# Regrouping of the interaction (gram) units per chunk in the DLRM tower kernel

A Trainium2 kernel in raw Bass, reviewed for correctness before it was run.

## The reference

~~~python
import numpy as np
import jax
import jax.numpy as jnp
def _softmax(x, axis=-1):
    return jax.nn.softmax(x, axis=axis)
def _gelu(x):
    return jax.nn.gelu(x, approximate=True)
def _silu(x):
    return jax.nn.silu(x)
def _sigmoid(x):
    return jax.nn.sigmoid(x)
def _layernorm(x, axis=-1, eps=1e-05):
    m = jnp.mean(x, axis=axis, keepdims=True)
    v = jnp.var(x, axis=axis, keepdims=True)
    return (x - m) / jnp.sqrt(v + eps)
def _scatter_add(tgt, idx, src, axis=0):
    return tgt.at[idx].add(src)
def _segment_sum(src, seg, n):
    return jax.ops.segment_sum(src, seg, n)
kernel_name = 'mk_dlrm_tower_d1_rec_r8_e1ff2c'
def setup_inputs(seed: int=0):
    np.random.seed(seed)
    _w = jnp.asarray
    def _rec_inputs():
        import jax
        import jax.numpy as jnp
        _tk = jax.random.key(seed)
        ids = jnp.stack([jax.random.randint(jax.random.fold_in(_tk, 200 + f), (512,), 0, v, jnp.int32) for f, v in enumerate([125000, 12500, 1000, 1000, 1250, 1250, 12500, 12500, 1250, 12500, 1000, 1000, 1000, 12500, 1000, 1000, 1250, 1000, 12500, 1250, 1000, 1000, 1250, 12500, 12500, 1000, 1000])], axis=1)
        tbl_0 = 0.05 * jax.random.normal(jax.random.fold_in(_tk, 500 + 0), (125000, 128), jnp.float32)
        tbl_1 = 0.05 * jax.random.normal(jax.random.fold_in(_tk, 500 + 1), (12500, 128), jnp.float32)
        tbl_2 = 0.05 * jax.random.normal(jax.random.fold_in(_tk, 500 + 2), (1000, 128), jnp.float32)
        tbl_3 = 0.05 * jax.random.normal(jax.random.fold_in(_tk, 500 + 3), (1000, 128), jnp.float32)
        tbl_4 = 0.05 * jax.random.normal(jax.random.fold_in(_tk, 500 + 4), (1250, 128), jnp.float32)
        tbl_5 = 0.05 * jax.random.normal(jax.random.fold_in(_tk, 500 + 5), (1250, 128), jnp.float32)
        tbl_6 = 0.05 * jax.random.normal(jax.random.fold_in(_tk, 500 + 6), (12500, 128), jnp.float32)
        tbl_7 = 0.05 * jax.random.normal(jax.random.fold_in(_tk, 500 + 7), (12500, 128), jnp.float32)
        tbl_8 = 0.05 * jax.random.normal(jax.random.fold_in(_tk, 500 + 8), (1250, 128), jnp.float32)
        tbl_9 = 0.05 * jax.random.normal(jax.random.fold_in(_tk, 500 + 9), (12500, 128), jnp.float32)
        tbl_10 = 0.05 * jax.random.normal(jax.random.fold_in(_tk, 500 + 10), (1000, 128), jnp.float32)
        tbl_11 = 0.05 * jax.random.normal(jax.random.fold_in(_tk, 500 + 11), (1000, 128), jnp.float32)
        tbl_12 = 0.05 * jax.random.normal(jax.random.fold_in(_tk, 500 + 12), (1000, 128), jnp.float32)
        tbl_13 = 0.05 * jax.random.normal(jax.random.fold_in(_tk, 500 + 13), (12500, 128), jnp.float32)
        tbl_14 = 0.05 * jax.random.normal(jax.random.fold_in(_tk, 500 + 14), (1000, 128), jnp.float32)
        tbl_15 = 0.05 * jax.random.normal(jax.random.fold_in(_tk, 500 + 15), (1000, 128), jnp.float32)
        tbl_16 = 0.05 * jax.random.normal(jax.random.fold_in(_tk, 500 + 16), (1250, 128), jnp.float32)
        tbl_17 = 0.05 * jax.random.normal(jax.random.fold_in(_tk, 500 + 17), (1000, 128), jnp.float32)
        tbl_18 = 0.05 * jax.random.normal(jax.random.fold_in(_tk, 500 + 18), (12500, 128), jnp.float32)
        tbl_19 = 0.05 * jax.random.normal(jax.random.fold_in(_tk, 500 + 19), (1250, 128), jnp.float32)
        tbl_20 = 0.05 * jax.random.normal(jax.random.fold_in(_tk, 500 + 20), (1000, 128), jnp.float32)
        tbl_21 = 0.05 * jax.random.normal(jax.random.fold_in(_tk, 500 + 21), (1000, 128), jnp.float32)
        tbl_22 = 0.05 * jax.random.normal(jax.random.fold_in(_tk, 500 + 22), (1250, 128), jnp.float32)
        tbl_23 = 0.05 * jax.random.normal(jax.random.fold_in(_tk, 500 + 23), (12500, 128), jnp.float32)
        tbl_24 = 0.05 * jax.random.normal(jax.random.fold_in(_tk, 500 + 24), (12500, 128), jnp.float32)
        tbl_25 = 0.05 * jax.random.normal(jax.random.fold_in(_tk, 500 + 25), (1000, 128), jnp.float32)
        tbl_26 = 0.05 * jax.random.normal(jax.random.fold_in(_tk, 500 + 26), (1000, 128), jnp.float32)
        _rk = jax.random.fold_in(_tk, 7)
        r_bottom_mlp_out = 4.13588e-05 + 0.999923 * jax.random.normal(jax.random.fold_in(_rk, 101), (512, 128), jnp.float32)
        W_top1 = 0.0405887 * jax.random.normal(jax.random.fold_in(_tk, 801), (607, 512), jnp.float32)
        W_top2 = 0.0441942 * jax.random.normal(jax.random.fold_in(_tk, 802), (512, 256), jnp.float32)
        W_top3 = 0.0625 * jax.random.normal(jax.random.fold_in(_tk, 803), (256, 1), jnp.float32)
        b_top1 = jnp.zeros((512,), jnp.float32)
        b_top2 = jnp.zeros((256,), jnp.float32)
        return (r_bottom_mlp_out, ids, tbl_0, tbl_1, tbl_2, tbl_3, tbl_4, tbl_5, tbl_6, tbl_7, tbl_8, tbl_9, tbl_10, tbl_11, tbl_12, tbl_13, tbl_14, tbl_15, tbl_16, tbl_17, tbl_18, tbl_19, tbl_20, tbl_21, tbl_22, tbl_23, tbl_24, tbl_25, tbl_26, W_top1, b_top1, W_top2, b_top2, W_top3)
    r_bottom_mlp_out, ids, tbl_0, tbl_1, tbl_2, tbl_3, tbl_4, tbl_5, tbl_6, tbl_7, tbl_8, tbl_9, tbl_10, tbl_11, tbl_12, tbl_13, tbl_14, tbl_15, tbl_16, tbl_17, tbl_18, tbl_19, tbl_20, tbl_21, tbl_22, tbl_23, tbl_24, tbl_25, tbl_26, W_top1, b_top1, W_top2, b_top2, W_top3 = _rec_inputs()
    def _L0_rec_setup():
        import jax, jax.numpy as jnp
        import numpy as np
        NUM_FEATURES = 27
        def _tril_indices(F):
            idx = []
            for i in range(F):
                for j in range(i):
                    idx.append(i * F + j)
            return np.asarray(idx, dtype=np.int32)
        TRIL_IDX = _tril_indices(NUM_FEATURES)
        key = jax.random.key(seed)
        k1, k2 = jax.random.split(key)
        B, F, D = (8192, NUM_FEATURES, 128)
        features = jax.random.normal(k1, (B, F, D), dtype=jnp.float32)
        bottom_mlp_out = jax.random.normal(k2, (B, D), dtype=jnp.float32)
        return {'features': features, 'bottom_mlp_out': bottom_mlp_out}
    _L0_rec_all = _L0_rec_setup()
    _L0_rec_in = {k: v for k, v in _L0_rec_all.items() if k in ()}
    del _L0_rec_all
    return {'r_bottom_mlp_out': r_bottom_mlp_out, 'ids': ids, 'tbl_0': tbl_0, 'tbl_1': tbl_1, 'tbl_2': tbl_2, 'tbl_3': tbl_3, 'tbl_4': tbl_4, 'tbl_5': tbl_5, 'tbl_6': tbl_6, 'tbl_7': tbl_7, 'tbl_8': tbl_8, 'tbl_9': tbl_9, 'tbl_10': tbl_10, 'tbl_11': tbl_11, 'tbl_12': tbl_12, 'tbl_13': tbl_13, 'tbl_14': tbl_14, 'tbl_15': tbl_15, 'tbl_16': tbl_16, 'tbl_17': tbl_17, 'tbl_18': tbl_18, 'tbl_19': tbl_19, 'tbl_20': tbl_20, 'tbl_21': tbl_21, 'tbl_22': tbl_22, 'tbl_23': tbl_23, 'tbl_24': tbl_24, 'tbl_25': tbl_25, 'tbl_26': tbl_26, 'W_top1': W_top1, 'b_top1': b_top1, 'W_top2': W_top2, 'b_top2': b_top2, 'W_top3': W_top3}
def reference(r_bottom_mlp_out, ids, tbl_0, tbl_1, tbl_2, tbl_3, tbl_4, tbl_5, tbl_6, tbl_7, tbl_8, tbl_9, tbl_10, tbl_11, tbl_12, tbl_13, tbl_14, tbl_15, tbl_16, tbl_17, tbl_18, tbl_19, tbl_20, tbl_21, tbl_22, tbl_23, tbl_24, tbl_25, tbl_26, W_top1, b_top1, W_top2, b_top2, W_top3):
    import jax
    import jax.numpy as jnp
    def _L0_rec_ref(features, bottom_mlp_out):
        import jax, jax.numpy as jnp
        import numpy as np
        NUM_FEATURES = 27
        def _tril_indices(F):
            idx = []
            for i in range(F):
                for j in range(i):
                    idx.append(i * F + j)
            return np.asarray(idx, dtype=np.int32)
        TRIL_IDX = _tril_indices(NUM_FEATURES)
        B = features.shape[0]
        F = features.shape[1]
        interactions = jnp.einsum('bfd,bgd->bfg', features, features)
        interactions = interactions.reshape(B, F * F)
        x = interactions[:, TRIL_IDX]
        return jnp.concatenate([bottom_mlp_out, x], axis=1)
    e = jnp.stack([tbl_0[ids[:, 0]], tbl_1[ids[:, 1]], tbl_2[ids[:, 2]], tbl_3[ids[:, 3]], tbl_4[ids[:, 4]], tbl_5[ids[:, 5]], tbl_6[ids[:, 6]], tbl_7[ids[:, 7]], tbl_8[ids[:, 8]], tbl_9[ids[:, 9]], tbl_10[ids[:, 10]], tbl_11[ids[:, 11]], tbl_12[ids[:, 12]], tbl_13[ids[:, 13]], tbl_14[ids[:, 14]], tbl_15[ids[:, 15]], tbl_16[ids[:, 16]], tbl_17[ids[:, 17]], tbl_18[ids[:, 18]], tbl_19[ids[:, 19]], tbl_20[ids[:, 20]], tbl_21[ids[:, 21]], tbl_22[ids[:, 22]], tbl_23[ids[:, 23]], tbl_24[ids[:, 24]], tbl_25[ids[:, 25]], tbl_26[ids[:, 26]]], axis=1)
    z = _L0_rec_ref(e, r_bottom_mlp_out)
    z = z.reshape(z.shape[0], -1)
    h = jnp.concatenate([z, r_bottom_mlp_out], axis=1)
    h = jnp.maximum(h @ W_top1 + b_top1, 0.0)
    h = jnp.maximum(h @ W_top2 + b_top2, 0.0)
    y = h @ W_top3
    return y
_drawn_inputs = setup_inputs
def setup_inputs(seed=0):
    import zlib
    import numpy as np
    out = dict(_drawn_inputs(seed))
    spreads = {'b_top1': (0.0, 0.1), 'b_top2': (0.0, 0.1)}
    factors = {'tbl_0': 4.702,
     'tbl_1': 5.223,
     'tbl_2': 4.407,
     'tbl_3': 4.161,
     'tbl_4': 4.783,
     'tbl_5': 4.168,
     'tbl_6': 4.796,
     'tbl_7': 3.91,
     'tbl_8': 4.563,
     'tbl_9': 5.006,
     'tbl_10': 4.309,
     'tbl_11': 4.538,
     'tbl_12': 4.241,
     'tbl_13': 4.299,
     'tbl_14': 4.73,
     'tbl_15': 4.951,
     'tbl_16': 4.781,
     'tbl_17': 5.113,
     'tbl_18': 4.228,
     'tbl_19': 4.802,
     'tbl_20': 4.243,
     'tbl_21': 4.925,
     'tbl_22': 4.71,
     'tbl_23': 4.868,
     'tbl_24': 4.291,
     'tbl_25': 4.907,
     'tbl_26': 4.431}
    for name, (base, spread) in spreads.items():
        noise = np.random.default_rng([zlib.crc32(name.encode()), seed]).standard_normal(out[name].shape)
        drawn = base * np.exp(spread * noise) if base else spread * noise
        out[name] = jnp.asarray(drawn.astype(out[name].dtype))
    for name, factor in factors.items():
        out[name] = (out[name] * factor).astype(out[name].dtype)
    return out
~~~

## The kernel before

This version passed the check below.

~~~python
from contextlib import ExitStack
from itertools import combinations
import concourse.bass as bass
from concourse import mybir
F32 = mybir.dt.float32
F16 = mybir.dt.float16
I16 = mybir.dt.int16
F32R = mybir.dt.float32r
I32 = mybir.dt.int32
ALU = mybir.AluOpType
ACT = mybir.ActivationFunctionType
P = 128
QUAD = 32
PER_GRAM = P // QUAD
N_ONE_HOT = 9
N_LATE = 2
LATE_FROM = 2
WARM_UP = (20, 14)
TABLE_RING = 5
TABLE_K = 8
ACT_BLOCKS = (1, 2)
LOW_PARTS = 4
IN_FLIGHT = 2
ONE_HOT_ROWS = 2048
SIDE = 2
TOGETHER = 1
def pair_slots(feat):
    cols = feat - 1
    tiles = 3
    extra = cols - 2 * tiles * PER_GRAM
    short = [extra + 1 + tiles * (PER_GRAM - 1 - r) for r in range(PER_GRAM)]
    long = [cols + 1 - tiles * (PER_GRAM - r) for r in range(PER_GRAM)]
    free_row = [min(long[r] + tiles - 1, QUAD - 1 - (short[r] + tiles - 1)) for r in range(PER_GRAM)]
    free_row[-1] = QUAD - (short[-1] + tiles - 1)
    extra_row = free_row[-1] - extra
    assert extra >= 0 and cols < QUAD
    for r in range(PER_GRAM):
        assert free_row[r] >= long[r] + tiles - 1 and free_row[r] + short[r] + tiles - 1 <= QUAD - (r < PER_GRAM - 1)
    assert extra_row >= long[-1] + extra - 1
    return tiles, extra, short, long, free_row, extra_row
def plan_tables(vocab):
    least = min(vocab)
    small = [f for f in range(len(vocab)) if vocab[f] == least and least % TABLE_K == 0 and least < ONE_HOT_ROWS]
    def runs_without(one_hot):
        runs = []
        for f in range(len(vocab)):
            if f in one_hot:
                continue
            if runs and runs[-1][-1] == f - 1 and len(runs[-1]) < 4:
                runs[-1].append(f)
            else:
                runs.append([f])
        return runs
    choices = [(fs, late) for fs in combinations(small, N_ONE_HOT)
               for late in combinations([f for f in small if f not in fs], N_LATE)]
    one_hot, late = min(choices, key=lambda c: len(runs_without(c[0])) + len(runs_without(c[0] + c[1])))
    return one_hot, late, runs_without(one_hot), runs_without(one_hot + late)
def dlrm_tower_kernel(nc, bottom_t, ids, ids_t, tables, w1_ab, w1_tiles, w2, b2, w3, out):
    B, FEAT = ids.shape
    D = bottom_t.shape[0]
    N1, N2 = w2.shape
    CHUNKS = B // P
    COLS = FEAT - 1
    TILES, EXTRA, SHORT, LONG, FREE_ROW, EXTRA_ROW = pair_slots(FEAT)
    STAGE = EXTRA + TILES
    GROUPS = P // PER_GRAM
    GSTEP = QUAD * TOGETHER
    PER_BANK = 512 // GSTEP
    BANKS = 4
    GRAM_ROWS = QUAD * (TOGETHER - 1) + COLS
    K1 = N1 // P
    BANK = 512
    one_hot, late, early_runs, late_runs = plan_tables([t.shape[0] for t in tables])
    loaded = one_hot + late
    N_ALL = len(loaded)
    LATE_COL = LATE_FROM * P
    act_blocks = [ACT_BLOCKS[n % 2] * (n < N_ONE_HOT) for n in range(N_ALL)]
    ACT_HOT_BY = [sum(act_blocks[:n + 1]) for n in range(N_ALL)]
    DVE_HOT_BY = [(n + 1) * TABLE_K - ACT_HOT_BY[n] for n in range(N_ALL)]
    LAST = CHUNKS - 1
    sizes = [[16, 16]] * LAST + [[8, 8, 8, 8]]
    gram_units, banks_used = [], 0
    for c in range(CHUNKS):
        for u, n in enumerate(sizes[c]):
            gram_units.append((c, sum(sizes[c][:u]), n, banks_used % BANKS * PER_BANK))
            banks_used += -(-n // PER_BANK)
    UNITS_BY = [sum(len(sizes[b]) for b in range(c + 1)) for c in range(CHUNKS)]
    runs = [list(early_runs if c < LATE_FROM else late_runs) for c in range(CHUNKS)]
    end_run = runs[LAST].pop()
    runs[LAST] += [end_run[:-1], end_run[-1:]]
    RUNS = [len(runs[c]) for c in range(CHUNKS)]
    LATE_RUNS = [2 * (c == LAST) for c in range(CHUNKS)]
    BETWEEN = [3, 2, 0]
    AFTER_DENSE1 = UNITS_BY[LAST] - 2
    EARLY_RUNS = min(N_ONE_HOT - 1, RUNS[0])
    DVE_LATER = max(N_ONE_HOT - 4, 0)
    slot = {f: i for i, f in enumerate(f for run in runs[0] for f in run)}
    TBL_ROWS = tables[one_hot[0]].shape[0]
    TP = TBL_ROWS // TABLE_K
    TP16 = TP // 16 * 16
    pt_order = [(c, i) for c in range(CHUNKS) for i in range(RUNS[c])]
    with ExitStack() as ctx:
        def sb(name, shape, dt=F32):
            return ctx.enter_context(nc.sbuf_tensor(name, shape, dt))
        def ps(name, shape):
            return ctx.enter_context(nc.psum_tensor(name, shape, F32))
        def sem(name):
            return ctx.enter_context(nc.semaphore(name))
        ids_sb = sb("ids_sb", [P, CHUNKS * FEAT], I32)
        ids_b = sb("ids_b", [P, TABLE_RING, B], I16)
        row_i = sb("row_i", [P, TABLE_K], I32)
        row_f = sb("row_f", [P, TABLE_K])
        tbl = sb("tbl", [P, TABLE_RING, TABLE_K, D])
        high = sb("high", [P, 2, TABLE_K, D], F32R)
        low = sb("low", [P, 2, TABLE_K, D], F32R)
        hot = sb("hot", [P, 2, TABLE_K, B], F32R)
        away = sb("away", [P, B])
        rows = sb("rows", [P, 2, len(slot), D])
        ET = sb("ET", [P, CHUNKS, P // SIDE, QUAD, SIDE])
        Z = sb("Z", [P, 2, 2 * STAGE, P])
        W1Z = sb("W1Z", [P, TILES, N1])
        W1A_B = sb("W1A_B", [P, 2, N1])
        W1AB = sb("W1AB", [P, N1])
        W2S = sb("W2S", [P, K1, N2])
        W3S = sb("W3S", [P, N2])
        b2_sb = sb("b2_sb", [P, N2])
        ident = sb("ident", [P, P])
        ones = sb("ones", [1, P])
        warm = sb("warm", [P, P], F16)
        botT = sb("botT", [P, CHUNKS, P])
        H1T = sb("H1T", [P, K1, P])
        H2 = sb("H2", [P, N2])
        prod = sb("prod", [P, N2])
        y = sb("y", [P, CHUNKS])
        pT = [ps(f"pT{i}", [P, BANK]) for i in range(2)]
        pG = ps("pG", [P, BANKS * PER_BANK * GSTEP])
        pH = ps("pH", [P, K1 * P])
        pF = ps("pF", [P, N2])
        spare_use = (LAST, RUNS[LAST] - 2)
        pH_last = pT[pt_order.index(spare_use) % 2]
        ids_in = sem("ids_in")
        tbl_in = [sem(f"tbl_in_{n}") for n in range(N_ALL)]
        ids_b_in = [sem(f"ids_b_in_{n}") for n in range(N_ALL)]
        bot_in = sem("bot_in")
        w1ab_in = sem("w1ab_in")
        weights_in = sem("weights_in")
        w1z_in = sem("w1z_in")
        rows_in = [[sem(f"rows_in_{c}_{i}") for i in range(RUNS[c])] for c in range(CHUNKS)]
        ident_zero = sem("ident_zero")
        ident_done = sem("ident_done")
        row_i_done = sem("row_i_done")
        row_f_done = sem("row_f_done")
        high_done = sem("high_done")
        low_done = sem("low_done")
        hot_done = sem("hot_done")
        away_done = sem("away_done")
        hot_act_done = sem("hot_act_done")
        looked_up = sem("looked_up")
        lookup_moved = sem("lookup_moved")
        pads_done = sem("pads_done")
        w1ab_done = sem("w1ab_done")
        transposed = sem("transposed")
        et_act = sem("et_act")
        et_dve = sem("et_dve")
        grams = sem("grams")
        z_act = sem("z_act")
        z_dve = sem("z_dve")
        packed = sem("packed")
        packed_pool = sem("packed_pool")
        packed_act = sem("packed_act")
        warm_done = sem("warm_done")
        dense1 = sem("dense1")
        z_zeroed = sem("z_zeroed")
        ones_done = sem("ones_done")
        h1_done = sem("h1_done")
        dense2 = sem("dense2")
        h2_done = sem("h2_done")
        y_done = sem("y_done")
        out_done = sem("out_done")
        block = ctx.enter_context(nc.Block())
        def mover(i):
            return (et_dve, et_act)[i % 2]
        def moved_until(c, i):
            return sum(len(range(i % 2, RUNS[b], 2)) for b in range(c)) + i // 2 + 1
        def transposed_until(c, i):
            return sum(RUNS[:c]) + i + 1
        def units_of(c):
            return range(UNITS_BY[c] - len(sizes[c]), UNITS_BY[c])
        def unit_before(k):
            _, _, n, at = gram_units[k]
            return max((j for j in range(k) if gram_units[j][3] < at + n and at < gram_units[j][3] + gram_units[j][2]), default=None)
        def columns(n):
            return slice(LATE_COL if n >= N_ONE_HOT else 0, B)
        def lookup_bank(n):
            if n >= N_ONE_HOT:
                return pF[:, 0:B - LATE_COL]
            return pG[:, n % 2 * (BANKS // 2) * BANK:n % 2 * (BANKS // 2) * BANK + B]
        def pack(eng, c, r):
            n = SHORT[r] + TILES - 1
            return eng.dma_start(Z[QUAD * r + FREE_ROW[r]:QUAD * r + FREE_ROW[r] + n, c % 2, STAGE + EXTRA:2 * STAGE, :],
                                 Z[QUAD * r:QUAD * r + n, c % 2, EXTRA:STAGE, :])
        def pack_extra(eng, c):
            at = P - QUAD
            return eng.dma_start(Z[at + EXTRA_ROW:at + EXTRA_ROW + EXTRA, c % 2, STAGE + EXTRA:STAGE + 2 * EXTRA, :],
                                 Z[at:at + EXTRA, c % 2, 0:EXTRA, :])
        @block.sync
        def _(sp):
            sp.dma_start(ids_sb[:, :], ids.rearrange("(p c) f -> p (c f)", c=CHUNKS)).then_inc(ids_in, 16)
            for n, f in enumerate(loaded):
                if n >= TABLE_RING:
                    sp.wait_ge(hot_done, DVE_HOT_BY[n - TABLE_RING])
                    sp.wait_ge(away_done, ACT_HOT_BY[n - TABLE_RING])
                    sp.wait_ge(low_done, (n - TABLE_RING + 1) * LOW_PARTS)
                elif n >= IN_FLIGHT:
                    sp.wait_ge(tbl_in[n - IN_FLIGHT], 32)
                elif n:
                    sp.wait_ge(ids_b_in[n - 1], 16)
                at = columns(n)
                sp.dma_start(ids_b[:, n % TABLE_RING, at], ids_t[f:f + 1, at].to_broadcast([P, at.stop - at.start])
                             ).then_inc(ids_b_in[n], 16)
                t = tables[f].rearrange("(p k) d -> p k d", k=TABLE_K)
                sp.dma_start(tbl[0:TP16, n % TABLE_RING, :, :], t[0:TP16, :, :]).then_inc(tbl_in[n], 16)
                sp.dma_start(tbl[TP16:TP, n % TABLE_RING, :, :], t[TP16:TP, :, :]).then_inc(tbl_in[n], 16)
            sp.wait_ge(tbl_in[N_ALL - 1], 32)
            sp.dma_start(W1A_B[:, :, :], w1_ab).then_inc(w1ab_in, 16)
            sp.dma_start(botT[:, :, :], bottom_t.rearrange("d (c p) -> d c p", c=CHUNKS)).then_inc(bot_in, 16)
            sp.wait_ge(w1ab_in, 16)
            sp.dma_start(W1Z[:, :, :], w1_tiles).then_inc(w1z_in, 16)
            sp.dma_start(b2_sb[:, :], b2.rearrange("(a n) -> a n", a=1).to_broadcast([P, N2])).then_inc(weights_in, 16)
            sp.dma_start(W2S[:, :, :], w2.rearrange("(k p) n -> p k n", p=P)).then_inc(weights_in, 16)
            sp.dma_start(W3S[:, :], w3.rearrange("n a -> a n").to_broadcast([P, N2])).then_inc(weights_in, 16)
            for c in range(CHUNKS):
                sp.wait_ge(z_dve, UNITS_BY[c])
                sp.wait_ge(z_act, UNITS_BY[c])
                for r in range(PER_GRAM if c < LAST else PER_GRAM // 2):
                    pack(sp, c, r).then_inc(packed, 16)
                if c < LAST:
                    pack_extra(sp, c).then_inc(packed, 16)
            sp.wait_ge(y_done, CHUNKS)
            sp.dma_start(out.rearrange("(p c) a -> p (c a)", c=CHUNKS), y[:, :]).then_inc(out_done, 16)
            sp.wait_ge(out_done, 16)
        @block.gpsimd
        def _(pool):
            pool.wait_ge(ident_zero, 1)
            pool.affine_select(out=ident[:, :], in_=ident[:, :], compare_op=ALU.not_equal, fill=1.0,
                               base=0, pattern=[[-1, P]], channel_multiplier=1).then_inc(ident_done, 1)
            pool.iota(row_i[:, :], pattern=[[1, TABLE_K]], base=0, channel_multiplier=TABLE_K).then_inc(row_i_done, 1)
            pool.wait_ge(ids_in, 16)
            for c in range(CHUNKS):
                for i, run in enumerate(runs[c]):
                    if c >= 2:
                        pool.wait_ge(transposed, transposed_until(c - 2, max(
                            j for j, before in enumerate(runs[c - 2]) if set(before) & set(run))))
                    for f in run:
                        pool.indirect_dma_start(
                            out=rows[:, c % 2, slot[f], :], out_offset=None, in_=tables[f][:, :],
                            in_offset=bass.IndirectOffsetOnAxis(ap=ids_sb[:, c * FEAT + f:c * FEAT + f + 1], axis=0),
                        ).then_inc(rows_in[c][i], 16)
            pool.wait_ge(z_dve, UNITS_BY[LAST])
            pool.wait_ge(z_act, UNITS_BY[LAST])
            pack(pool, LAST, PER_GRAM - 1).then_inc(packed_pool, 16)
        def move_run(engine_copy, eng, c, i):
            eng.wait_ge(transposed, transposed_until(c, i))
            f0, n = runs[c][i][0], len(runs[c][i])
            engine_copy(ET[:, c, :, f0:f0 + n, :].rearrange("d q f a -> d f q a"),
                        pT[pt_order.index((c, i)) % 2][:, 0:n * P].rearrange("d (f q a) -> d f q a", q=P // SIDE, a=SIDE)
                        ).then_inc(mover(i), 1)
        def move_gram(engine_copy, eng, k, half, moved):
            c, g0, count, at_bank = gram_units[k]
            eng.wait_ge(grams, k + 1)
            if c >= 2 and g0 == 0:
                eng.wait_ge(dense1, c - 1)
            at = g0 * PER_GRAM
            for s in (2 * half, 2 * half + 1):
                for r in range(PER_GRAM):
                    n = TILES + EXTRA * (r == PER_GRAM - 1)
                    by = LONG[r] - SHORT[r]
                    at_col = at_bank * GSTEP + COLS * (s % TOGETHER) + SHORT[r] + TILES - n - 1
                    corner = pG[QUAD * s:QUAD * s + COLS, at_col:at_col + 1]
                    to = Z[QUAD * r:QUAD * r + COLS, c % 2, :, at:at + count * PER_GRAM
                           ].rearrange("m (g t) (j s a) -> m g t j s a", g=2, s=PER_GRAM, a=SIDE)
                    of = bass.AP(tensor=corner.tensor, offset=corner.offset,
                                 ap=[corner.ap[0], [by, 2], [1, n], [SIDE * GSTEP, count // SIDE], [GSTEP, SIDE]])
                    last = engine_copy(to[:, :, STAGE - n:STAGE, :, s, :], of)
            last.then_inc(moved, 1)
        @block.scalar
        def _(act):
            def make_high(n):
                act.wait_ge(tbl_in[n], 32)
                if n >= 2:
                    act.wait_ge(looked_up, n - 1)
                nc.scalar.copy(high[0:TP, n % 2, :, :], tbl[0:TP, n % TABLE_RING, :, :]).then_inc(high_done, 1)
            def one_hot_blocks(n):
                act.wait_ge(ids_b_in[n], 16)
                if n == 0:
                    act.wait_ge(row_f_done, 1)
                for k in range(TABLE_K - act_blocks[n], TABLE_K):
                    made = ACT_HOT_BY[n] - (TABLE_K - k)
                    if made:
                        act.wait_ge(hot_act_done, made)
                    nc.scalar.activation(away[0:TP, :], ids_b[0:TP, n % TABLE_RING, :], ACT.Abs, scale=-1.0,
                                         bias=row_f[0:TP, k:k + 1]).then_inc(away_done, 1)
                    act.wait_ge(away_done, made + 1)
                    if n >= 2:
                        act.wait_ge(looked_up, n - 1)
                    nc.scalar.activation(hot[0:TP, n % 2, k, :], away[0:TP, :],
                                         ACT.Relu, scale=-1.0, bias=1.0).then_inc(hot_act_done, 1)
            def move_lookup(n):
                act.wait_ge(looked_up, n + 1)
                nc.scalar.copy(ET[:, columns(n).start // P:CHUNKS, :, loaded[n], :].rearrange("d c q a -> d (c q) a"),
                               lookup_bank(n).rearrange("d (q a) -> d q a", a=SIDE)).then_inc(lookup_moved, 1)
            def zero_pads():
                nc.scalar.memzero(ET[:, :, :, FEAT:QUAD, :].rearrange("d c q f a -> d (c q) (f a)")).then_inc(pads_done, 1)
            zero_pads()
            make_high(0)
            one_hot_blocks(0)
            for n in range(N_ONE_HOT):
                if n + 1 < N_ONE_HOT:
                    make_high(n + 1)
                    one_hot_blocks(n + 1)
                if n:
                    move_lookup(n - 1)
                if n >= 2 and (n - 2) % 2 == 1 and n - 2 < EARLY_RUNS:
                    move_run(nc.scalar.copy, act, 0, n - 2)
            make_high(N_ONE_HOT)
            move_lookup(N_ONE_HOT - 1)
            def relu_h1(c):
                act.wait_ge(dense1, c + 1)
                half = K1 // 2
                for k in (0, half):
                    src = pH[:, k * P:(k + half) * P]
                    if c == LAST and k == half:
                        act.wait_ge(dense1, c + 2)
                        src = pH_last[:, 0:half * P]
                    nc.scalar.activation(H1T[:, k:k + half, :].rearrange("n k p -> n (k p)"),
                                         src, ACT.Relu).then_inc(h1_done, 1)
            def runs_of(c, first, end):
                for i in range(first, end):
                    if i % 2 == 1:
                        move_run(nc.scalar.copy, act, c, i)
            runs_of(0, max(N_ONE_HOT - 2, 0), RUNS[0])
            act.wait_ge(z_zeroed, 1)
            act.wait_ge(ones_done, 1)
            for c in range(LAST):
                first, *others = units_of(c)
                if c == 0:
                    make_high(N_ONE_HOT + 1)
                move_gram(nc.scalar.copy, act, first, 1, z_act)
                runs_of(c + 1, 0, BETWEEN[c])
                if c == 0:
                    move_lookup(N_ONE_HOT)
                if c:
                    relu_h1(c - 1)
                for k in others:
                    move_gram(nc.scalar.copy, act, k, 1, z_act)
                if c == 0:
                    move_lookup(N_ONE_HOT + 1)
                runs_of(c + 1, BETWEEN[c], RUNS[c + 1] - LATE_RUNS[c + 1])
                runs_of(c + 1, RUNS[c + 1] - LATE_RUNS[c + 1], RUNS[c + 1])
            for k in units_of(LAST):
                if k == AFTER_DENSE1:
                    relu_h1(LAST - 1)
                move_gram(nc.scalar.copy, act, k, 1, z_act)
            act.wait_ge(z_dve, UNITS_BY[LAST])
            act.wait_ge(z_act, UNITS_BY[LAST])
            pack(nc.scalar, LAST, PER_GRAM // 2).then_inc(packed_act, 16)
            pack_extra(nc.scalar, LAST).then_inc(packed_act, 16)
            relu_h1(LAST)
        @block.vector
        def _(dve):
            nc.vector.memset(ident[:, :], 0.0).then_inc(ident_zero, 1)
            nc.vector.memset(warm[:, :], 0.0).then_inc(warm_done, 1)
            nc.vector.memset(Z[:, :, :, :], 0.0).then_inc(z_zeroed, 1)
            dve.wait_ge(row_i_done, 1)
            nc.vector.tensor_copy(row_f[:, :], row_i[:, :]).then_inc(row_f_done, 1)
            dve.wait_ge(z_zeroed, 1)
            nc.vector.memset(Z[0:QUAD, :, 2 * STAGE - 1, :], 1.0).then_inc(ones_done, 1)
            nc.vector.memset(ones[:, :], 1.0).then_inc(ones_done, 1)
            dve.wait_ge(row_f_done, 1)
            def prepare(n):
                dve.wait_ge(ids_b_in[n], 16)
                if n >= 2:
                    dve.wait_ge(looked_up, n - 1)
                step = TABLE_K // LOW_PARTS
                for k in range(TABLE_K - act_blocks[n]):
                    part = k - 1
                    if 0 <= part < LOW_PARTS:
                        at = slice(part * step, (part + 1) * step)
                        dve.wait_ge(high_done, n + 1)
                        nc.vector.tensor_tensor(low[0:TP, n % 2, at, :], tbl[0:TP, n % TABLE_RING, at, :],
                                                high[0:TP, n % 2, at, :], ALU.subtract).then_inc(low_done, 1)
                    nc.vector.tensor_scalar(hot[0:TP, n % 2, k, columns(n)], ids_b[0:TP, n % TABLE_RING, columns(n)],
                                            row_f[0:TP, k:k + 1], None, ALU.is_equal).then_inc(hot_done, 1)
            for n in range(N_ONE_HOT):
                prepare(n)
                if n >= 2 and (n - 2) % 2 == 0 and n - 2 < min(EARLY_RUNS, DVE_LATER):
                    move_run(nc.vector.tensor_copy, dve, 0, n - 2)
            def dense3(c):
                dve.wait_ge(dense2, c + 1)
                if c == 0:
                    dve.wait_ge(weights_in, 3 * 16)
                if c:
                    dve.wait_ge(y_done, c)
                h2 = pF
                if c < LAST:
                    nc.vector.tensor_tensor(H2[:, :], pF[:, :], b2_sb[:, :], ALU.add).then_inc(h2_done, 1)
                    dve.wait_ge(h2_done, c + 1)
                    h2 = H2
                nc.vector.scalar_tensor_tensor(out=prod[:, :], in0=h2[:, :], scalar=0.0, in1=W3S[:, :],
                                               op0=ALU.max, op1=ALU.mult, accum_out=y[:, c:c + 1]).then_inc(y_done, 1)
            def runs_of(c, first, end):
                for i in range(first, end):
                    if i % 2 == 0:
                        move_run(nc.vector.tensor_copy, dve, c, i)
            runs_of(0, DVE_LATER, RUNS[0])
            prepare(N_ONE_HOT)
            for c in range(LAST):
                first, *others = units_of(c)
                move_gram(nc.vector.tensor_copy, dve, first, 0, z_dve)
                runs_of(c + 1, 0, BETWEEN[c])
                if c == 0:
                    prepare(N_ONE_HOT + 1)
                    dve.wait_ge(w1ab_in, 16)
                    nc.vector.tensor_tensor(W1AB[:, :], W1A_B[:, 0, :], W1A_B[:, 1, :], ALU.add).then_inc(w1ab_done, 1)
                for k in others:
                    move_gram(nc.vector.tensor_copy, dve, k, 0, z_dve)
                runs_of(c + 1, BETWEEN[c], RUNS[c + 1] - LATE_RUNS[c + 1])
                if c:
                    dense3(c - 1)
                runs_of(c + 1, RUNS[c + 1] - LATE_RUNS[c + 1], RUNS[c + 1])
            for k in units_of(LAST):
                move_gram(nc.vector.tensor_copy, dve, k, 0, z_dve)
            dense3(LAST - 1)
            dense3(LAST)
        @block.tensor
        def _(pe):
            def free_pt(use):
                k = pt_order.index(use)
                if k >= 2:
                    before = pt_order[k - 2]
                    pe.wait_ge(mover(before[1]), moved_until(*before))
                return pT[k % 2]
            def transpose_run(c, i):
                pe.wait_ge(rows_in[c][i], 16 * len(runs[c][i]))
                bank = free_pt((c, i))
                for x, f in enumerate(runs[c][i]):
                    last = nc.tensor.transpose(bank[:, x * P:(x + 1) * P], rows[:, c % 2, slot[f], :], ident[:, :])
                last.then_inc(transposed, 1)
            def dense_layer2(c):
                if c == 0:
                    pe.wait_ge(lookup_moved, N_ALL)
                if 0 < c < LAST:
                    pe.wait_ge(h2_done, c)
                for k in range(K1):
                    if k % (K1 // 2) == 0:
                        pe.wait_ge(h1_done, 2 * c + k // (K1 // 2) + 1)
                    last = nc.tensor.matmul(pF[:, :], H1T[:, k, :], W2S[:, k, :],
                                            start=k == 0 and c < LAST, stop=k == K1 - 1)
                last.then_inc(dense2, 1)
            pe.wait_ge(warm_done, 1)
            for x in range(sum(WARM_UP)):
                nc.tensor.matmul(pF[:, 0:P], warm[:, :], warm[:, :], start=True, stop=True)
            def look_up(n):
                if 2 <= n < N_ONE_HOT:
                    pe.wait_ge(lookup_moved, n - 1)
                elif n > N_ONE_HOT:
                    pe.wait_ge(lookup_moved, n)
                half = TABLE_K // 2
                first, second = range(half), range(half, TABLE_K)
                for x, (part, blocks) in enumerate(((high, first), (low, first), (high, second), (low, second))):
                    if x == 0:
                        pe.wait_ge(high_done, n + 1)
                    for k in blocks:
                        if part is high and k < TABLE_K - act_blocks[n]:
                            pe.wait_ge(hot_done, DVE_HOT_BY[n] - (TABLE_K - act_blocks[n]) + k + 1)
                        elif part is high:
                            pe.wait_ge(hot_act_done, ACT_HOT_BY[n] - (TABLE_K - k) + 1)
                        else:
                            pe.wait_ge(low_done, n * LOW_PARTS + k * LOW_PARTS // TABLE_K + 1)
                        last = nc.tensor.matmul(lookup_bank(n), part[0:TP, n % 2, k, :],
                                                hot[0:TP, n % 2, k, columns(n)],
                                                start=x == 0 and k == 0, stop=x == 3 and k == TABLE_K - 1)
                last.then_inc(looked_up, 1)
            for n in range(N_ONE_HOT):
                look_up(n)
                if 0 < n <= EARLY_RUNS:
                    if n == 1:
                        pe.wait_ge(ident_done, 1)
                    transpose_run(0, n - 1)
            for i in range(EARLY_RUNS, RUNS[0]):
                transpose_run(0, i)
            def dense_layer1(c, weights, acts, units=range(K1), first=False, last=False):
                for k in units:
                    bank, at, clears = pH, k, k == 0
                    if c == LAST and k >= K1 // 2:
                        bank, at, clears = pH_last, k - K1 // 2, k == K1 // 2
                    done = nc.tensor.matmul(bank[:, at * P:(at + 1) * P], weights[:, k * P:(k + 1) * P], acts,
                                            start=first and clears, stop=last, skip_group_check=True)
                return done
            def dense_layer1_bottom(c, units=range(K1)):
                if c:
                    pe.wait_ge(h1_done, 2 * c)
                else:
                    pe.wait_ge(bot_in, 16)
                    pe.wait_ge(w1ab_done, 1)
                if c == LAST and K1 - 1 in units:
                    pe.wait_ge(mover(spare_use[1]), moved_until(*spare_use))
                dense_layer1(c, W1AB, botT[:, c, :], units, first=True)
            def gram_unit(k):
                c, g0, count, at_bank = gram_units[k]
                if unit_before(k) is not None:
                    pe.wait_ge(z_dve, unit_before(k) + 1)
                    pe.wait_ge(z_act, unit_before(k) + 1)
                for j in range(count):
                    q0 = (g0 + j) // SIDE * PER_GRAM
                    four = ET[:, c, q0:q0 + PER_GRAM, :, (g0 + j) % SIDE]
                    at = (at_bank + j) * GSTEP
                    for s in range(0, PER_GRAM, TOGETHER):
                        some = four[:, s:s + TOGETHER]
                        last = nc.tensor.matmul(pG[QUAD * s:QUAD * s + GRAM_ROWS, at:at + TOGETHER * COLS],
                                                some.rearrange("d s f -> d (s f)")[:, 0:GRAM_ROWS], some[:, :, 1:FEAT],
                                                start=True, stop=True, tile_position=(0, QUAD * s))
                last.then_inc(grams, 1)
            def pair_tile(c, t, units=range(K1)):
                return dense_layer1(c, W1Z[:, t, :], Z[:, c % 2, STAGE + EXTRA + t, :], units, last=t == TILES - 1)
            def wait_packed(c):
                if c < LAST:
                    pe.wait_ge(packed, 16 * (PER_GRAM + 1) * (c + 1))
                else:
                    pe.wait_ge(packed, 16 * ((PER_GRAM + 1) * LAST + PER_GRAM // 2))
                    pe.wait_ge(packed_act, 2 * 16)
                    pe.wait_ge(packed_pool, 16)
            pe.wait_ge(pads_done, 1)
            pe.wait_ge(lookup_moved, N_ONE_HOT)
            for c in range(LAST):
                for i in range(max(RUNS[c] - 2, 0), RUNS[c]):
                    pe.wait_ge(mover(i), moved_until(c, i))
                waiting = list(range(RUNS[c + 1] - LATE_RUNS[c + 1]))
                def next_run(until):
                    if waiting and waiting[0] < until:
                        transpose_run(c + 1, waiting.pop(0))
                first, *others = units_of(c)
                gram_unit(first)
                next_run(BETWEEN[c])
                if c == 0:
                    look_up(N_ONE_HOT)
                if c > 1:
                    dense_layer1_bottom(c - 1)
                if c:
                    wait_packed(c - 1)
                    for t in range(TILES):
                        next_run(BETWEEN[c])
                        done = pair_tile(c - 1, t)
                    done.then_inc(dense1, 1)
                else:
                    pe.wait_ge(weights_in, 3 * 16)
                    pe.wait_ge(ones_done, 1)
                    pe.wait_ge(w1z_in, 16)
                while waiting and waiting[0] < BETWEEN[c]:
                    next_run(BETWEEN[c])
                for k in others:
                    gram_unit(k)
                next_run(len(RUNS) * P)
                if c == 0:
                    dense_layer1_bottom(c)
                    look_up(N_ONE_HOT + 1)
                next_run(len(RUNS) * P)
                if c:
                    dense_layer2(c - 1)
                if c + 1 == LAST:
                    dense_layer1_bottom(c)
                while waiting:
                    next_run(len(RUNS) * P)
                for i in range(RUNS[c + 1] - LATE_RUNS[c + 1], RUNS[c + 1]):
                    transpose_run(c + 1, i)
            for i in range(RUNS[LAST] - 2, RUNS[LAST]):
                pe.wait_ge(mover(i), moved_until(LAST, i))
            for k in units_of(LAST):
                if k == AFTER_DENSE1:
                    wait_packed(LAST - 1)
                    for t in range(TILES):
                        done = pair_tile(LAST - 1, t)
                    done.then_inc(dense1, 1)
                gram_unit(k)
            dense_layer2(LAST - 1)
            dense_layer1_bottom(LAST)
            pe.wait_ge(ones_done, 2)
            pe.wait_ge(h2_done, LAST)
            nc.tensor.matmul(pF[:, :], ones[0:1, :], b2_sb[0:1, :], start=True, stop=False)
            wait_packed(LAST)
            for units in (range(K1 // 2), range(K1 // 2, K1)):
                for t in range(TILES):
                    done = pair_tile(LAST, t, units)
                done.then_inc(dense1, 1)
            dense_layer2(LAST)
def kernel(**inputs):
    import numpy as np
    import concourse.bacc as bacc
    from concourse.bass_utils import run_bass_kernel_spmd
    n_tables = sum(name.startswith("tbl_") for name in inputs)
    tables = [np.ascontiguousarray(inputs[f"tbl_{i}"]) for i in range(n_tables)]
    bottom = np.asarray(inputs["r_bottom_mlp_out"])
    ids = np.ascontiguousarray(inputs["ids"])
    w1 = np.asarray(inputs["W_top1"])
    w2 = np.ascontiguousarray(inputs["W_top2"])
    n_ids, feat = ids.shape
    d, n1 = bottom.shape[1], w1.shape[1]
    chunks = n_ids // P
    pair_rows = feat * (feat - 1) // 2
    tiles, extra, short, long, free_row, extra_row = pair_slots(feat)
    w1_tiles = np.zeros((P, tiles, n1), w1.dtype)
    def put(f, row, t):
        at = d + f * (f - 1) // 2
        w1_tiles[row:row + f, t] = w1[at:at + f]
    for r in range(PER_GRAM):
        for t in range(tiles):
            put(long[r] + t, QUAD * r, t)
            put(short[r] + t, QUAD * r + free_row[r], t)
    for t in range(extra):
        put(t + 1, P - QUAD + extra_row, t)
    w1_tiles[QUAD - 1, tiles - 1] = np.asarray(inputs["b_top1"])
    w1_ab = np.ascontiguousarray(np.stack([w1[0:d], w1[d + pair_rows:d + pair_rows + d]], axis=1))
    def by_chunk(a):
        return np.ascontiguousarray(a.reshape(P, chunks, -1).transpose(2, 1, 0).reshape(-1, n_ids))
    nc = bacc.Bacc("TRN2", target_bir_lowering=False, num_devices=1)
    arrays = {}
    def given(name, a):
        arrays[f"in_{name}"] = a
        return nc.dram_tensor(f"in_{name}", a.shape, mybir.dt.from_np(a.dtype), kind="ExternalInput").ap()
    out = nc.dram_tensor("out_y", (n_ids, 1), F32, kind="ExternalOutput").ap()
    dlrm_tower_kernel(nc, given("bottom_t", by_chunk(bottom)), given("ids", ids), given("ids_t", by_chunk(ids).view(np.int16)[:, ::2].copy()),
                      [given(f"tbl_{i}", t) for i, t in enumerate(tables)],
                      given("w1_ab", w1_ab), given("w1_tiles", w1_tiles), given("W_top2", w2),
                      given("b_top2", np.ascontiguousarray(inputs["b_top2"])),
                      given("W_top3", np.ascontiguousarray(inputs["W_top3"])), out)
    r = run_bass_kernel_spmd(nc, [arrays], core_ids=[0])
    return r.results[0]["out_y"]
~~~

## The change

The kernel computes each chunk's pairwise feature products on TensorE into `pG`, and VectorE and ScalarE then move them into `Z`. The change makes each of the first three chunks a single unit of 32 gram groups over two PSUM banks, in place of two units of 16. That halves the number of `move_gram` instructions and semaphore steps for those chunks and gives each copy twice the data. The last chunk keeps its four units of 8, so its tail still overlaps.

~~~diff
--- before.py
+++ after.py
@@ -77,9 +77,9 @@
     act_blocks = [ACT_BLOCKS[n % 2] * (n < N_ONE_HOT) for n in range(N_ALL)]
     ACT_HOT_BY = [sum(act_blocks[:n + 1]) for n in range(N_ALL)]
     DVE_HOT_BY = [(n + 1) * TABLE_K - ACT_HOT_BY[n] for n in range(N_ALL)]
     LAST = CHUNKS - 1
-    sizes = [[16, 16]] * LAST + [[8, 8, 8, 8]]
+    sizes = [[32]] * LAST + [[8, 8, 8, 8]]
     gram_units, banks_used = [], 0
     for c in range(CHUNKS):
         for u, n in enumerate(sizes[c]):
             gram_units.append((c, sum(sizes[c][:u]), n, banks_used % BANKS * PER_BANK))
~~~

## The check

The check is the build for the chip, then a run in the instruction-level simulator with its race detector on. The run must end, and the outputs must be finite and agree with the reference within bounds. The ways it can end:

A. it passes
B. a data race: two accesses to the same memory (SBUF, PSUM or DRAM) that nothing orders, a PSUM bank conflict among them
C. a semaphore race: a wait that different increments can meet, or an increment or clear that is not ordered with a wait and can change what the wait sees
D. deadlock or hang: instructions wait on each other for ever, whether the build finds the cycle, the simulator stops, or the run times out
E. NaN or inf turns up in an output or on the way
F. wrong values: finite, but they differ from the reference by more than the check allows
G. a read of memory that was never written or still holds another tile's data, or an access out of bounds
H. the build refuses the kernel: no space, an operand or instruction that the hardware rules do not allow, or a check of the builder such as low-precision accumulation
I. the chip stops the program with an error

## The review, before the run

**Constants.** `CHUNKS=4`, `PER_BANK=16`, `BANKS=4`. `gram_units` becomes (0,0,32,0), (1,0,32,32), (2,0,32,0), then (3,·,8,·) at 32, 48, 0 and 16. `UNITS_BY=[1,2,3,7]` and `AFTER_DENSE1=5`, still the third unit of the last chunk. `others` is empty for chunks 0 to 2.

**Bounds and layout.** A matmul writes 26 columns at a step of 32, so none crosses a bank. The largest `move_gram` read is 1024 + 15·64 + 32 + 21 + 4 = 2041, below 2048. `to` and `of` both have shape [26, 2, n, 16, 2], and column `j*8+s*2+a` matches the ET item. A copy now spans two adjacent banks. The Trainium skill's "Advanced Engine Details and Errata" allows a multi-bank PSUM read in one instruction.

**PSUM reuse.** `unit_before` gives None, None, 0, 1, 1, 2, 2. Every rewrite of a `pG` bank therefore waits on both `z_dve` and `z_act` of its last reader. VectorE reads quadrants 0 and 1 and ScalarE reads 2 and 3, so they do not collide. The one-hot lookups used banks 0 and 2, and `pe.wait_ge(lookup_moved, N_ONE_HOT)` precedes the first unit.

**Z reuse.** `if c >= 2 and g0 == 0` waits for `dense1 >= c-1`, which covers the two Z buffers. The ones row reaches SP through ScalarE, which waits for `z_zeroed` and `ones_done` before its first `z_act` increment.

**Deadlock.** All three loop trips were traced, with `RUNS=[6,6,6,7]`. In trip 0, T(1,3) needs ScalarE's copy of (1,1), which comes before `move_lookup(9)`. T(1,5) needs (1,3), which follows `look_up(10)`. In trips 1 and 2, `wait_packed(c-1)` needs only moves from the previous trip. The last chunk's units 5 and 6 need `z >= 3`. No cycle was found.

**Semaphore `packed`: the least trusted place.** One semaphore counts the SP pack DMAs of every chunk, five per chunk before the last. `wait_packed(c)` asks for `16 * (PER_GRAM + 1) * (c + 1)`: 80, then 160, then 240. A wait for 80 proves chunk 0 only if chunk 1's DMAs cannot add to `packed` until PE has passed that wait or all of chunk 0's have completed.

SP issues chunk 1's packs after `sp.wait_ge(z_dve, UNITS_BY[c])` and the same wait on `z_act`.

- Before the change the threshold was 4. The fourth move needed the fourth gram unit, which PE issued from `for k in others` after `wait_packed(0)`. That path held chunk 1's increments behind the wait for 80.
- After the change the threshold is 2. It needs only `gram_unit(first)` of trip 1, which PE issues before `wait_packed(c - 1)`. `move_gram` has no `dense1` wait for chunk 1, and SP never waits on `packed`.

So 64 from chunk 0 and 16 from chunk 1 could meet the wait for 80 while one chunk 0 pack is still moving. PE would then read an incomplete `Z[:, 0]`.

The same gap returns one trip later. Chunk 2's packs need `z >= 3`, from a gram unit issued before `wait_packed(1)`. The `dense1 >= 1` wait proves only that `wait_packed(0)` passed. Chunk 3 stays safe, because its packs need all seven units and units 5 and 6 follow `wait_packed(2)`.

Issuing all packs from SP does not close the gap. The Trainium skill's "DMA: Bandwidth & Descriptors" says completion is not FIFO per issuing engine, and that DMAs in flight on one semaphore can fill each other's count. Simulated timing probably finishes chunk 0's packs early, so the values would likely be right. A race detector that works from ordering should still object.

**Numerics.** Products and accumulation flags are unchanged. Each gram matmul uses `start=True, stop=True`.

Chances: A 15%, B 7%, C 70%, D 2%, E 1%, F 1%, G 1%, H 2%, I 1%.

Forecast: C.

## The result

The version failed with a semaphore race.

~~~text
SemaphoreRace: SP (I-125) increments semaphore 171:packed from 80 to 96 and is not ordered after PE (I-1656)'s wait for it >= 80, which can be met by SP (I-118) (incremented it to 16), SP (I-119) (incremented it to 32), SP (I-120) (incremented it to 48), SP (I-121) (incremented it to 64), SP (I-122) (incremented it to 80) and also by SP (I-119) (incremented it to 32), SP (I-120) (incremented it to 48), SP (I-121) (incremented it to 64), SP (I-122) (incremented it to 80) and this update: on hardware the wait may pass after either.
~~~

## Why

The fault is that `packed` counts the pack DMAs of every chunk, and the new `sizes = [[32]] * LAST + [[8, 8, 8, 8]]` removes what kept chunk 1's increments behind PE's wait for chunk 0.

**The count.** For each chunk before the last, SP issues four `pack(sp, c, r).then_inc(packed, 16)` and one `pack_extra(sp, c).then_inc(packed, 16)`, which makes 5 × 16 = 80. PE waits with `pe.wait_ge(packed, 16 * (PER_GRAM + 1) * (c + 1))`, which is 80 for chunk 0. Five increments of 16 meet that wait, whichever chunks they come from.

**Before the change.** With two units per chunk, `UNITS_BY` began 2, 4, 6. SP issued chunk 1's packs only after `sp.wait_ge(z_dve, UNITS_BY[c])` and its `z_act` twin had seen 4. The fourth move needs the unit with index 3. PE issues that unit from `for k in others:` in trip 1, after `wait_packed(c - 1)`. The chain was PE's wait, then the unit, then `grams`, then the moves, then SP. The same chain covered chunk 2 (threshold 6, unit 5). For chunk 3 (threshold 10), units 8 and 9 follow `wait_packed(LAST - 1)`.

**After the change.** `UNITS_BY` begins 1, 2, 3, and `others` is empty for chunks 0 to 2. Chunk 1's packs need two moves on each engine, so only the unit with index 1. That unit is `gram_unit(first)` of trip 1, which PE issues before `wait_packed(0)`. No other edge replaces the lost one:
- `move_gram` waits for `dense1` only under `if c >= 2 and g0 == 0`.
- On ScalarE, `relu_h1(0)` comes after chunk 1's `move_gram`.
- SP never waits on `packed`.

**The message.** I-118 to I-122 are chunk 0's five packs, bringing `packed` to 80. I-125, which takes it from 80 to 96, is therefore chunk 1's first pack. The tool's second way to meet the wait leaves out I-118 and adds I-125: 64 + 16 = 80. PE could then run `pair_tile(0, t)` before chunk 0's first pack has landed in `Z[:, 0]`.

The same reading of the code leaves chunk 2's packs unordered with `wait_packed(1)`. Their moves wait for `dense1 >= 1`, which proves only that `wait_packed(0)` has passed. The message names only one race, so this second one is not confirmed by the tool. Chunk 3 keeps its order, because units 5 and 6 follow `wait_packed(2)`.

**Repair (not run).** No repaired version is shown. Restoring `[[16, 16]] * LAST` returns to the version that passed, but leaves the shared count dependent on how units are split. To keep the larger units, give each chunk its own semaphore:
- `packed = [sem(f"packed_{c}") for c in range(CHUNKS)]`
- both SP packs use `.then_inc(packed[c], 16)`
- `wait_packed(c)` waits for `packed[c]` at 16 * (PER_GRAM + 1) before the last chunk, and at 16 * (PER_GRAM // 2) for the last

Another chunk's DMA then cannot meet a wait, so this cures the cause and does not merely quiet the check. The Pool and ScalarE packs of the last chunk already have `packed_pool` and `packed_act` and need no change.

**Not settled.** Nothing shows whether a version so repaired passes, what the larger units do to its time, or whether any value was wrong in the failing run. The message does place all five of chunk 0's increments before I-125 in the simulated order.

## On a chip

Harm is possible: PE could multiply `Z[:, 0]` while a chunk 0 pack is still landing, and the result could be wrong values without an error. This rests on the code and on the Trainium skill's "DMA: Bandwidth & Descriptors", which says that two DMAs in flight on one semaphore can fill each other's count, reports stale reads on trn2 from this, and says that an HWDGE copy on fewer than 16 engines posts part of its 16 at once. Whether chip timing would ever bring the two chunks' packs close enough together is not shown.

## The review in hindsight

The forecast was right, and the cause it named is the one the tool reported. The step that decided it was asking which gram unit each SP threshold needs and on which side of `wait_packed(c - 1)` PE issues that unit. It did this for both values of `sizes`: at threshold 4 the unit lies behind the wait, and at threshold 2 it is `gram_unit(first)`, ahead of it. The sum of 64 from chunk 0 and 16 from chunk 1 matches the message's second set exactly.

It also closed the tempting excuse that one engine issues all the packs, by noting that completion is not FIFO per issuing engine. Its guess that simulated timing finishes chunk 0's packs first agrees with the message's 80 to 96. Its claim of a second gap at chunk 2 follows from the code, but the message names only the first gap and does not confirm it.

## What to carry to other kernels

When work units are merged or split, recompute every semaphore threshold derived from the unit count, and find which instruction now produces the last increment each threshold needs. If that producer moves ahead of a wait in program order, the wait no longer holds back, through that producer, what comes after the threshold. A cumulative count shared by several batches of DMAs, with a wait for each batch, is safe only while the next batch cannot start before the wait for the previous one has passed, or before the previous batch has fully completed. Issuing all the DMAs from one engine does not give that order, and a separate semaphore for each batch keeps another batch's increments out of the count.
